# A change to a kernel

A Trainium2 kernel in raw Bass for eight cores. Each change is traced through the code before it is run; then its result is given, and at the end why.

## The inputs

From the reference program:

~~~python
kernel_name = 'mk_seq_preln_d1_jaxref_1024_676e24'
def setup_inputs(seed: int = 0):
    np.random.seed(seed)
    _w = jnp.asarray
    def _L0_attn_setup():
        import jax, jax.numpy as jnp
        import numpy as np
        key = jax.random.key(seed)
        k1, k2, k3 = jax.random.split(key, 3)
        B, S, D, N = (2, 2048, 1024, 16)
        H = D // N
        x = jax.random.normal(k1, (B, S, D), dtype=jnp.float32)
        W_qkv = jax.random.normal(k2, (N, D, 3 * H), dtype=jnp.float32) / np.sqrt(D).astype(np.float32)
        W_out = jax.random.normal(k3, (N, H, D), dtype=jnp.float32) / np.sqrt(D).astype(np.float32)
        return {'x': x, 'W_qkv': W_qkv, 'W_out': W_out}
    _L0_attn_in = _L0_attn_setup()
    def _L0_ffn_setup():
        import jax, jax.numpy as jnp
        import numpy as np
        B, S, D = (4, 2048, 1024)
        N_EXPERTS, EXPERT_SIZE = (16, 256)
        WIDTH = N_EXPERTS * EXPERT_SIZE
        key = jax.random.key(seed)
        k_x, k_w1, k_w2, k_g = jax.random.split(key, 4)
        x = jax.random.normal(k_x, (B, S, D), dtype=jnp.float32)
        w1 = jax.random.normal(k_w1, (D, WIDTH), dtype=jnp.float32) / np.sqrt(D).astype(np.float32)
        b1 = jnp.zeros((WIDTH,), dtype=jnp.float32)
        w2 = jax.random.normal(k_w2, (WIDTH, D), dtype=jnp.float32) / np.sqrt(WIDTH).astype(np.float32)
        b2 = jnp.zeros((D,), dtype=jnp.float32)
        return {'x': x, 'w1': w1, 'b1': b1, 'w2': w2, 'b2': b2}
    _L0_ffn_in = _L0_ffn_setup()
    _d = {
        "L0_attn_x": _L0_attn_in["x"],
        "L0_attn_W_qkv": _L0_attn_in["W_qkv"],
        "L0_attn_W_out": _L0_attn_in["W_out"],
        "L0_ffn_w1": _L0_ffn_in["w1"],
        "L0_ffn_b1": _L0_ffn_in["b1"],
        "L0_ffn_w2": _L0_ffn_in["w2"],
        "L0_ffn_b2": _L0_ffn_in["b2"],
    }
    _x0 = _d["L0_attn_x"]
    _d["L0_attn_x"] = jax.random.normal(jax.random.fold_in(jax.random.key(seed), 1), (8, 2048, 1024), dtype=_x0.dtype)
    del _x0
    return _d
~~~

## The kernel

This version passes the check below.

~~~python
import numpy as np
from contextlib import ExitStack
import concourse.bass as bass
import concourse.mybir as mybir
from concourse.bass_utils import run_bass_kernel_spmd
F32 = mybir.dt.float32
BF16 = mybir.dt.bfloat16
AF = mybir.ActivationFunctionType
ALU = mybir.AluOpType
AP = bass.AP
S = 2048
D = 1024
NH = 16
HD = 64
NPAIR = NH // 2
TC = 16
DC = 8
W1N = 4096
NWW = 32
TF = 512
NG = S // TF
EPS = 1e-5
NEG = -1e10
STEPS = [(qb, j) for qb in range(4) for j in range(4 * qb + 4)]
NST = len(STEPS)
NSTEP = NPAIR * NST
NP = 5
WLAG, FLAG = 4, 7
ORDER = """
    pffff pf pfp ff
    pppp pffff fpfpp pf pfpp ppp pfpp pffpf
    pfff fpfpp pffff ff pfpp pfpfp pfp pfff pp p pf pfpfp
    pfpp pfff ffpfppp pfff pfff pfpf pfp pfp pfpp pp pfp pfpfpf - pfpp pp pppp
""".split()
ORDER = [o.replace("-", "") for o in ORDER]
assert len(ORDER) == NST
FIRST = [sum(o.count("f") for o in ORDER[:i]) for i in range(NST + 1)]
assert FIRST[NST] == 64
def pv_steps():
    out, half = [], 0
    for n in range(NSTEP):
        for _ in range(ORDER[n % NST].count("p") if n > 0 else 0):
            if half < 2 * (n + 1):
                half += 1
                if half % 2 == 0:
                    out.append(n)
    return out + [NSTEP] * (NSTEP - len(out))
PV_STEP = pv_steps()
LAST = [n for n in range(NSTEP) if STEPS[n % NST][1] == 4 * STEPS[n % NST][0] + 3]
def step_cols(n):
    pair, si = divmod(n, NST)
    qb, j = STEPS[si]
    qlo = max(128 * j, 512 * qb)
    return pair, qb, j, qlo, 512 * (qb + 1) - qlo, qlo - 512 * qb
def is_last(n):
    qb, j = STEPS[n % NST]
    return j == 4 * qb + 3
def build_program():
    nc = bass.Bass("TRN2", target_bir_lowering=False)
    x_d = nc.dram_tensor("x", [S, D], F32, kind="ExternalInput")
    wqk_d = nc.dram_tensor("wqk", [NPAIR, 128, DC * 256], F32, kind="ExternalInput")
    wv_d = nc.dram_tensor("wv", [2, 128, DC * 512], F32, kind="ExternalInput")
    wout_d = nc.dram_tensor("wout", [NH, HD, D], F32, kind="ExternalInput")
    w1_d = nc.dram_tensor("w1", [D, W1N], F32, kind="ExternalInput")
    b1_d = nc.dram_tensor("b1", [128, NWW], F32, kind="ExternalInput")
    w2_d = nc.dram_tensor("w2", [W1N, D], F32, kind="ExternalInput")
    b2_d = nc.dram_tensor("b2", [1, D], F32, kind="ExternalInput")
    identf_d = nc.dram_tensor("identf", [128, 128], F32, kind="ExternalInput")
    maskd_d = nc.dram_tensor("maskd", [128, 256], F32, kind="ExternalInput")
    y_d = nc.dram_tensor("y", [S, D], F32, kind="ExternalOutput")
    w1b_d = nc.dram_tensor("w1b", [8, 128, DC * 512], BF16, kind="Internal")
    w2b_d = nc.dram_tensor("w2b", [128, NWW * D], BF16, kind="Internal")
    with ExitStack() as ctx:
        def sb(name, shape, dt):
            return ctx.enter_context(nc.sbuf_tensor(name, shape, dt))
        def sem(name):
            return ctx.enter_context(nc.semaphore(name))
        x_sb = sb("x_sb", [128, TC, D], F32)
        lnf_sb = sb("lnf_sb", [128, DC, S], BF16)
        wstage = sb("wstage", [128, 8, 1024], BF16)
        identb = sb("identb_sb", [128, 128], BF16)
        maskd = sb("maskd_sb", [128, 256], BF16)
        b1c_sb = sb("b1c_sb", [128, NWW], F32)
        ones_sb = sb("ones_sb", [128, 128], BF16)
        with nc.sbuf_tensor("wqk0_sb", [128, DC * 256], BF16) as wqk0_sb:
            pass
        b2_sb = sb("b2_sb", [128, D], F32)
        WBp_sb = sb("WBp_sb", [128, NPAIR, HD], F32)
        with nc.sbuf_tensor("lntm_sb", [128, 4, D], BF16) as lntm_sb:
            pass
        osc_sb = sb("osc_sb", [128, 2, 1024], F32)
        bst_sb = sb("bst_sb", [128, 2, 12], F32)
        bag_sb = sb("bag_sb", [128, 16, 2], F32)
        rsd_sb = sb("rsd_sb", [128, 16, 2], F32)
        r16_sb = sb("r16_sb", [128, 16], F32)
        cst_sb = sb("cst_sb", [128, 2], F32)
        actx = ExitStack()
        def asb(name, shape, dt):
            return actx.enter_context(nc.sbuf_tensor(name, shape, dt))
        v_all = asb("v_all", [128, TC, NPAIR, 192], BF16)
        qpair = asb("qpair", [128, 2, S], BF16)
        with nc.sbuf_tensor("k0_sb", [128, S], BF16):
            with nc.sbuf_tensor("wout_sb", [128, DC, D], BF16) as wout_sb:
                pass
        kpair = asb("kpair", [128, 2, S], BF16)
        p_sb = asb("p_sb", [128, NP, 1024], BF16)
        rec_sb = asb("rec_sb", [128, 512], F32)
        t_sb = asb("t_sb", [128, TC, 128], BF16)
        actx.close()
        w2hi_sb = sb("w2hi_sb", [128, 16, D], BF16)
        h1_sb = sb("h1_sb", [128, NWW, TF], BF16)
        lnf2_sb = sb("lnf2_sb", [128, 2, DC, TF], BF16)
        with nc.psum_tensor([128, 8, 1024], BF16) as arenab:
            pass
        arena = ctx.enter_context(nc.psum_tensor([128, 8, 512], F32))
        AR = 8 * 512
        def bankap(b, n=512, row0=0, rows=128):
            return AP(arena, row0 * AR + b * 512, [[AR, rows], [1, n]])
        def w2ap(ww, col):
            if ww < 16:
                return AP(lnf_sb, ww * D + col, [[16 * D, 128], [1, 512]])
            return AP(w2hi_sb, (ww - 16) * D + col, [[16 * D, 128], [1, 512]])
        def slotap(s, dims):
            return AP(wstage, s * 1024, [[8 * 1024, 128]] + dims)
        x_in = [sem(f"x_in{c}") for c in range(TC)]
        cst_in, mask_in, b1_in = sem("cst_in"), sem("mask_in"), sem("b1_in")
        wout_in = [sem(f"wout_in{i}") for i in range(4)]
        wv_in = [sem(f"wv_in{i}") for i in range(2)]
        wqk0_in = sem("wqk0_in")
        wqk_in = [sem(f"wqk_in{i}") for i in range(4)]
        w1_cast, w2_cast = sem("w1_cast"), sem("w2_cast")
        w1b_in = [sem(f"w1b_in{i}") for i in range(2)]
        w2b_in = [sem(f"w2b_in{i}") for i in range(4)]
        b2_in, y_out = sem("b2_in"), sem("y_out")
        pe_wb, pe_tp, pe_v, pe_qk = sem("pe_wb"), sem("pe_tp"), sem("pe_v"), sem("pe_qk")
        pe_s, pe_fh, pe_f = sem("pe_s"), sem("pe_fh"), sem("pe_f")
        pe_pvh, pe_pv = sem("pe_pvh"), sem("pe_pv")
        pe_f1, pe_f2 = sem("pe_f1"), sem("pe_f2")
        act_qk = sem("act_qk")
        act_rstd, act_lnf, act_v = sem("act_rstd"), sem("act_lnf"), sem("act_v")
        act_p = sem("act_p")
        act_k, act_oc = sem("act_k"), sem("act_oc")
        dve_init, dve_wb, dve_st = sem("dve_init"), sem("dve_wb"), sem("dve_st")
        dve_ln, dve_q = sem("dve_ln"), sem("dve_q")
        dve_oc, dve_t = sem("dve_oc"), sem("dve_t")
        dve_h1, dve_y = sem("dve_h1"), sem("dve_y")
        pool_b2, pool_ones = sem("pool_b2"), sem("pool_ones")
        def sync(e):
            for c in range(TC):
                e.dma_start(
                    x_sb[:, c, :], AP(x_d, c * 128 * D, [[D, 128], [1, D]])
                ).then_inc(x_in[c], 16)
            e.dma_start(b1c_sb[:, :], b1_d.ap()).then_inc(b1_in, 16)
            def w1_load(n):
                e.dma_start(
                    slotap(4 * (n % 2), [[1, DC * 512]]),
                    AP(w1b_d, (n % 8) * 128 * DC * 512, [[DC * 512, 128], [1, DC * 512]]),
                ).then_inc(w1b_in[n % 2], 16)
            e.wait_ge(w1_cast, 16 * 8)
            for n in range(2):
                e.wait_ge(pe_f, 24 + 4 * n)
                w1_load(n)
            e.wait_ge(w2_cast, 16 * 8)
            for i in range(4):
                if i == 2:
                    e.wait_ge(pe_pv, NSTEP)
                buf = lnf_sb if i < 2 else w2hi_sb
                e.dma_start(
                    AP(buf, (i % 2) * 8 * D, [[16 * D, 128], [1, 8 * D]]),
                    AP(w2b_d, i * 8 * D, [[NWW * D, 128], [1, 8 * D]]),
                ).then_inc(w2b_in[i], 16)
            for g in range(NG):
                for n in range(8 * g + 2, min(8 * g + 10, 8 * NG)):
                    e.wait_ge(pe_f1, 4 * (n - 2) + 4)
                    w1_load(n)
                for i in range(8 * g, 8 * g + 8):
                    e.wait_ge(dve_y, i + 1)
                    e.dma_start(
                        AP(y_d, (i // 2) * 128 * D + 512 * (i % 2), [[D, 128], [1, 512]]),
                        x_sb[:, i // 2, 512 * (i % 2):512 * (i % 2) + 512],
                    ).then_inc(y_out, 16)
            e.wait_ge(b1_in, 16)
            for c in range(TC):
                e.wait_ge(x_in[c], 16)
            for i in range(4):
                e.wait_ge(w2b_in[i], 16)
            for i in range(2):
                e.wait_ge(w1b_in[i], 16 * 16)
            e.wait_ge(y_out, 16 * 8 * NG)
        def gpsimd(e):
            e.dma_start(identb[:, :], identf_d.ap()).then_inc(cst_in, 16)
            e.dma_start(
                wqk0_sb[:, :], AP(wqk_d, 0, [[DC * 256, 128], [1, DC * 256]])
            ).then_inc(wqk0_in, 16)
            for h in range(2):
                if h == 1:
                    e.wait_ge(x_in[11], 16)
                    e.dma_start(maskd[:, :], maskd_d.ap()).then_inc(mask_in, 16)
                e.dma_start(
                    slotap(4 * h, [[1, DC * 512]]),
                    AP(wv_d, h * 128 * DC * 512, [[DC * 512, 128], [1, DC * 512]]),
                ).then_inc(wv_in[h], 16)
            e.wait_ge(x_in[TC - 1], 16)
            for k in range(4):
                e.dma_start(
                    wout_sb[:, 2 * k:2 * k + 2, :],
                    AP(wout_d, k * 256 * D, [[D, 128], [128 * D, 2], [1, D]]),
                ).then_inc(wout_in[k], 16)
            e.wait_ge(dve_ln, TC)
            e.memset(
                AP(v_all, 64, [[TC * NPAIR * 192, 128], [192, TC * NPAIR], [1, 64]]), 1.0
            ).then_inc(pool_ones)
            for n in range(1, NPAIR):
                if n <= 4:
                    e.wait_ge(pe_v, TC if n <= 2 else 2 * TC)
                else:
                    e.wait_ge(pe_f, 4 * (n - 4))
                e.dma_start(
                    slotap(2 * ((n - 1) % 4), [[1, DC * 256]]),
                    AP(wqk_d, n * 128 * DC * 256, [[DC * 256, 128], [1, DC * 256]]),
                ).then_inc(wqk_in[(n - 1) % 4], 16)
                if n == 4:
                    e.dma_start(b2_sb[:, :], AP(b2_d, 0, [[0, 128], [1, D]])).then_inc(b2_in, 16)
                if n >= 4:
                    for k in range(2 * n - 8, 2 * n - 6):
                        e.dma_start(
                            AP(w1b_d, k * 128 * DC * 512, [[DC * 512, 128], [512, DC], [1, 512]]),
                            AP(w1_d, 512 * k, [[W1N, 128], [128 * W1N, DC], [1, 512]]),
                        ).then_inc(w1_cast, 16)
                        e.dma_start(
                            AP(w2b_d, 4 * k * D, [[NWW * D, 128], [D, 4], [1, D]]),
                            AP(w2_d, 4 * k * 128 * D, [[D, 128], [128 * D, 4], [1, D]]),
                        ).then_inc(w2_cast, 16)
            e.wait_ge(b2_in, 16)
            for c in range(TC):
                e.wait_ge(dve_ln, TC + 4 * (c // 4) + 4)
                e.tensor_add(x_sb[:, c, :], x_sb[:, c, :], b2_sb[:, :]).then_inc(pool_b2)
            e.wait_ge(cst_in, 16)
            e.wait_ge(mask_in, 16)
            e.wait_ge(w1_cast, 16 * 8)
            e.wait_ge(w2_cast, 16 * 8)
            for i in range(4):
                e.wait_ge(wout_in[i], 16)
            e.wait_ge(wqk0_in, 16)
            for i in range(2):
                e.wait_ge(wv_in[i], 16)
            for i in range(4):
                e.wait_ge(wqk_in[i], 32 if i < 3 else 16)
        def tensor(e):
            def transposes(buf, bank):
                for dc in range(DC):
                    mm = e.transpose(
                        AP(arenab, bank * 1024 + dc * 128, [[2 * AR, 128], [1, 128]]),
                        lntm_sb[:, buf, dc * 128:(dc + 1) * 128], identb[:, :])
                mm.then_inc(pe_tp)
            def ln1_transposes(c):
                e.wait_ge(dve_ln, c + 1)
                if c >= 2:
                    e.wait_ge(act_lnf, c - 1)
                transposes(c % 4, c % 2)
            def v_half(u):
                h, c = divmod(u, TC)
                if c == 0:
                    e.wait_ge(wv_in[h], 16)
                if h == 0:
                    e.wait_ge(act_lnf, c + 1)
                if u >= 4:
                    e.wait_ge(act_v, u - 3)
                for dc in range(DC):
                    mm = e.matmul(
                        bankap(2 + u % 4),
                        lnf_sb[:, dc, c * 128:(c + 1) * 128],
                        AP(wstage, 4 * h * 1024 + dc * 512, [[8 * 1024, 128], [1, 512]]),
                        start=(dc == 0), stop=(dc == DC - 1),
                        skip_group_check=True)
                mm.then_inc(pe_v)
            def qk_first(m):
                ch, dc = divmod(m, DC)
                g, isk = ch // 2, ch % 2
                if m == 0:
                    e.wait_ge(wqk0_in, 16)
                if dc == 0:
                    e.wait_ge(act_lnf, 4 * g + 4)
                if dc == 0 and ch >= 2:
                    e.wait_ge(act_qk, ch - 1)
                mm = e.matmul(
                    bankap(6 + isk),
                    wqk0_sb[:, dc * 256 + isk * 128:dc * 256 + isk * 128 + 128],
                    lnf_sb[:, dc, g * 512:(g + 1) * 512],
                    start=(dc == 0), stop=(dc == DC - 1), skip_group_check=True)
                if dc == DC - 1:
                    mm.then_inc(pe_qk)
            def qk(pair, m):
                g, u = divmod(m, 16)
                turn, dc = u // 8, u % 8
                done = 4 * (pair - 1) + g
                if m == 0:
                    e.wait_ge(wqk_in[(pair - 1) % 4], 16 * ((pair - 1) // 4 + 1))
                if u == 0 and done == 0:
                    e.wait_ge(act_qk, 8)
                elif u == 0:
                    e.wait_ge(dve_q, done)
                    e.wait_ge(act_k, done)
                if u == 8:
                    e.wait_ge(pe_fh, done + 1)
                for isk in range(2):
                    r = 64 * (isk ^ turn)
                    mm = e.matmul(
                        bankap(6 + isk),
                        AP(wstage, r * 8192 + ((pair - 1) % 4) * 2048 + dc * 256 + isk * 128,
                           [[8 * 1024, 64], [1, 128]]),
                        lnf_sb[r:r + 64, dc, g * 512:(g + 1) * 512],
                        start=(u == 0), stop=(u == 15), skip_group_check=True)
                if u == 7:
                    mm.then_inc(pe_fh)
                if u == 15:
                    mm.then_inc(pe_f)
            def score(n):
                pair, qb, j, qlo, w, off = step_cols(n)
                pr, bank = pair % 2, 2 * (n % 2)
                if j == 0 and pair == 0:
                    e.wait_ge(act_qk, 2 * qb + 2)
                elif j == 0:
                    e.wait_ge(dve_q, 4 * (pair - 1) + qb + 1)
                    e.wait_ge(act_k, 4 * (pair - 1) + qb + 1)
                if n >= 2:
                    e.wait_ge(act_p, n - 1)
                for h in range(2):
                    mm = e.matmul(
                        AP(arena, (bank + h) * 512 + off, [[AR, 128], [1, w]]),
                        kpair[h * 64:(h + 1) * 64, pr, j * 128:(j + 1) * 128],
                        qpair[h * 64:(h + 1) * 64, pr, qlo:qlo + w],
                        start=True, stop=True, skip_group_check=True)
                if qlo == 128 * j:
                    if n == 0:
                        e.wait_ge(mask_in, 16)
                    for i in range(2):
                        for h in range(2):
                            mm = e.matmul(
                                AP(arena, (bank + h) * 512 + off + 64 * i, [[AR, 128], [1, 64]]),
                                maskd[h * 64:(h + 1) * 64, 128 * i:128 * i + 128],
                                identb[h * 64:(h + 1) * 64, h * 64:(h + 1) * 64],
                                start=False, stop=True, skip_group_check=True)
                mm.then_inc(pe_s)
            def pv(n, k):
                pair, qb, j, _, w, off = step_cols(n)
                turn = k ^ (n & 1)
                if k == 0:
                    e.wait_ge(act_p, n + 1)
                    if j == 0 and n > 0:
                        e.wait_ge(dve_oc, 4 * pair + qb)
                        e.wait_ge(act_oc, 4 * pair + qb)
                else:
                    e.wait_ge(pe_pvh, n + 1)
                for h in range(2):
                    r = 64 * (h ^ turn)
                    mm = e.matmul(
                        AP(arena, (4 + h) * 512 + off, [[AR, 128], [1, w]]),
                        v_all[r:r + 64, j, pair, 64 * h:64 * h + 128],
                        AP(p_sb, r * NP * 1024 + (n % NP) * 1024 + h * 512,
                           [[NP * 1024, 64], [1, w]]),
                        start=(j == 0 and k == 0), stop=(j == 4 * qb + 3 and k == 1),
                        skip_group_check=True)
                mm.then_inc(pe_pv if k else pe_pvh)
            e.wait_ge(cst_in, 16)
            for c in range(4):
                ln1_transposes(c)
            for m in range(16):
                qk_first(m)
            for u in range(3):
                v_half(u)
            for c in range(4, TC, 2):
                ln1_transposes(c)
                ln1_transposes(c + 1)
                v_half(c - 1)
                v_half(c)
                if c % 4 == 2:
                    for m in range(4 * (c - 2), 4 * (c - 2) + 16):
                        qk_first(m)
            v_half(TC - 1)
            e.wait_ge(dve_init, 1)
            for c in range(TC):
                if c == 12:
                    e.wait_ge(act_lnf, TC)
                    for kc in range(DC):
                        if kc % 2 == 0:
                            e.wait_ge(wout_in[kc // 2], 16)
                        for h in range(2):
                            mm = e.matmul(
                                bankap(h), ones_sb[:, 0:128],
                                wout_sb[:, kc, h * 512:(h + 1) * 512],
                                start=(kc == 0), stop=(kc == DC - 1), skip_group_check=True)
                    mm.then_inc(pe_wb)
                if c == TC - 1:
                    e.wait_ge(dve_wb, 1)
                    score(0)
                v_half(TC + c)
            e.wait_ge(act_v, 2 * TC - 2)
            score(1)
            e.wait_ge(act_v, 2 * TC)
            e.wait_ge(pool_ones, 1)
            half = 0
            for n in range(NSTEP):
                pair, si = divmod(n, NST)
                if n + 2 < NSTEP:
                    score(n + 2)
                m = FIRST[si]
                for what in ORDER[si]:
                    if what == "f":
                        if pair + 1 < NPAIR:
                            qk(pair + 1, m)
                        m += 1
                    elif n > 0 and half < 2 * (n + 1):
                        pv(half // 2, half % 2)
                        half += 1
            for half in range(half, 2 * NSTEP):
                pv(half // 2, half % 2)
            e.wait_ge(dve_oc, 4 * NPAIR)
            e.wait_ge(act_oc, 4 * NPAIR)
            for t in range(4):
                e.wait_ge(dve_ln, TC + t + 1)
                transposes(t, 4 + t)
            for g in range(NG):
                e.wait_ge(act_lnf, TC + 4 * g + 4)
                for ww in range(NWW):
                    n = NWW * g + ww
                    if ww % 4 == 0:
                        e.wait_ge(w1b_in[(n // 4) % 2], 16 * (n // 8 + 1))
                    if n >= 4:
                        e.wait_ge(dve_h1, n - 3)
                    for dc in range(DC):
                        mm = e.matmul(
                            bankap(ww % 4, TF),
                            AP(wstage, 4 * ((n // 4) % 2) * 1024 + dc * 512 + (ww % 4) * 128,
                               [[8 * 1024, 128], [1, 128]]),
                            lnf2_sb[:, g % 2, dc, :],
                            start=(dc == 0), stop=(dc == DC - 1), skip_group_check=True)
                    mm.then_inc(pe_f1)
                    if g + 1 < NG and ww in (16, 18, 20, 22):
                        t = (ww - 16) // 2
                        e.wait_ge(dve_ln, TC + 4 * (g + 1) + t + 1)
                        if t >= 2:
                            e.wait_ge(act_lnf, TC + 4 * (g + 1) + t - 1)
                        transposes(t, 4 + t % 2)
                for i in range(8 * g, 8 * g + 8):
                    c2, dh = (i // 2) % 4, i % 2
                    if i >= 2:
                        e.wait_ge(dve_y, i - 1)
                    for ww in range(NWW):
                        if i == 0 and ww % 8 == 0:
                            e.wait_ge(w2b_in[ww // 8], 16)
                        if i == 8 * g and ww >= 28:
                            e.wait_ge(dve_h1, NWW * g + ww + 1)
                        mm = e.matmul(
                            bankap(6 + dh), h1_sb[:, ww, 128 * c2:128 * c2 + 128],
                            w2ap(ww, 512 * dh),
                            start=(ww == 0), stop=(ww == NWW - 1), skip_group_check=True)
                    mm.then_inc(pe_f2)
        def scalar(e):
            def rstd(k, i0, n, st):
                e.wait_ge(dve_st, st)
                e.activation(
                    AP(rsd_sb, i0 * 2, [[32, 128], [2, n]]),
                    AP(bag_sb, i0 * 2 + 1, [[32, 128], [2, n]]),
                    AF.Ln, bias=cst_sb[:, 0:1])
                e.drain()
                e.activation(
                    AP(rsd_sb, i0 * 2 + 1, [[32, 128], [2, n]]),
                    AP(rsd_sb, i0 * 2, [[32, 128], [2, n]]),
                    AF.Exp, scale=-0.5).then_inc(act_rstd)
            def lnf_evict(idx, dst, bank):
                e.wait_ge(pe_tp, idx + 1)
                e.activation(
                    dst, AP(arenab, bank * 1024, [[2 * AR, 128], [128, 8], [1, 128]]),
                    AF.Identity).then_inc(act_lnf)
            def ln1_evict(c):
                lnf_evict(c, lnf_sb[:, :, c * 128:c * 128 + 128], c % 2)
            def v_evict(u):
                h, c = divmod(u, TC)
                e.wait_ge(pe_v, u + 1)
                e.activation(
                    AP(v_all, c * NPAIR * 192 + 4 * h * 192,
                       [[TC * NPAIR * 192, 128], [192, 4], [128, 2], [1, HD]]),
                    AP(arena, (2 + u % 4) * 512, [[AR, 128], [128, 4], [64, 2], [1, HD]]),
                    AF.Identity).then_inc(act_v)
            def qk_evict(ch):
                dst = kpair if ch % 2 else qpair
                g = ch // 2
                e.wait_ge(pe_qk, ch + 1)
                e.activation(
                    dst[:, 0, g * 512:(g + 1) * 512], bankap(6 + ch % 2), AF.Identity
                ).then_inc(act_qk)
            e.wait_ge(dve_init, 2)
            e.activation(cst_sb[:, 1:2], cst_sb[:, 0:1], AF.Ln)
            for i in range(2):
                rstd(i, 2 * i, 2, 2 * i + 2)
                ln1_evict(2 * i)
                ln1_evict(2 * i + 1)
            rstd(2, 4, 2, 6)
            qk_evict(0)
            qk_evict(1)
            for u in range(3):
                v_evict(u)
            for c in range(4, TC, 2):
                ln1_evict(c)
                ln1_evict(c + 1)
                v_evict(c - 1)
                if c + 2 < TC:
                    rstd(c // 2 + 1, c + 2, 2, c + 4)
                v_evict(c)
                if c % 4 == 2:
                    qk_evict((c - 2) // 2)
                    qk_evict((c - 2) // 2 + 1)
            v_evict(TC - 1)
            for c in range(TC):
                v_evict(TC + c)
            def k_evict(pair, g):
                e.wait_ge(pe_f, 4 * (pair - 1) + g + 1)
                e.activation(
                    kpair[:, pair % 2, g * 512:(g + 1) * 512], bankap(7), AF.Identity
                ).then_inc(act_k)
            def o_copy(ep):
                e.wait_ge(pe_pv, LAST[ep] + 1)
                if ep >= 2:
                    e.wait_ge(dve_t, ep - 1)
                e.activation(
                    osc_sb[:, ep % 2, 512:1024], bankap(5), AF.Identity).then_inc(act_oc)
            for n in range(NSTEP + 2):
                if n < NSTEP:
                    _, _, _, _, w, off = step_cols(n)
                    e.wait_ge(pe_s, n + 1)
                    if n >= NP:
                        e.wait_ge(pe_pv, n - NP + 1)
                    e.activation(
                        AP(p_sb, (n % NP) * 1024, [[NP * 1024, 128], [512, 2], [1, w]]),
                        AP(arena, 2 * (n % 2) * 512 + off, [[AR, 128], [512, 2], [1, w]]),
                        AF.Exp, scale=0.125).then_inc(act_p)
                for ep in range(4 * NPAIR):
                    if PV_STEP[LAST[ep]] == n - 1:
                        o_copy(ep)
                pair, si = divmod(n - 1, NST)
                if 0 <= pair < NPAIR - 1:
                    for g in range(FIRST[si] // 16, FIRST[si + 1] // 16):
                        k_evict(pair + 1, g)
            for g in range(NG):
                rstd(8 + g, 4 * (g % 2), 4, TC + 4 * g + 4)
                for t in range(4):
                    lnf_evict(
                        TC + 4 * g + t, lnf2_sb[:, g % 2, :, t * 128:t * 128 + 128],
                        4 + t if g == 0 else 4 + t % 2)
        def vector(e):
            def stats(src, idx):
                pb = idx % 2
                e.drain()
                e.bn_stats(bst_sb[:, pb, 0:6], x_sb[:, src, 0:512])
                e.bn_stats(bst_sb[:, pb, 6:12], x_sb[:, src, 512:1024])
                e.drain()
                e.bn_aggr(bag_sb[:, idx, :], bst_sb[:, pb, :]).then_inc(dve_st)
            def normalize(k, src, idx, buf, used):
                if used > 0:
                    e.wait_ge(pe_tp, used)
                e.drain()
                e.wait_ge(act_rstd, k + 1)
                e.tensor_scalar(
                    lntm_sb[:, buf, :], x_sb[:, src, :],
                    bag_sb[:, idx, 0:1], rsd_sb[:, idx, 1:2],
                    op0=ALU.subtract, op1=ALU.mult).then_inc(dve_ln)
            def q_evict(pair, g):
                e.wait_ge(pe_f, 4 * (pair - 1) + g + 1)
                e.tensor_copy(
                    qpair[:, pair % 2, g * 512:(g + 1) * 512], bankap(6)).then_inc(dve_q)
            def o_copy(ep):
                e.wait_ge(pe_pv, LAST[ep] + 1)
                e.tensor_copy(osc_sb[:, ep % 2, 0:512], bankap(4)).then_inc(dve_oc)
            def o_weights(ep):
                pair, qb = divmod(ep, 4)
                e.drain()
                e.wait_ge(act_oc, ep + 1)
                e.transpose(rec_sb[0:64, :], osc_sb[64:128, ep % 2, 0:512])
                e.transpose(rec_sb[64:128, :], osc_sb[0:64, ep % 2, 512:1024])
                e.drain()
                e.reciprocal(r16_sb[:, :], AP(rec_sb, 0, [[512, 128], [32, 16]]))
                e.drain()
                e.tensor_mul(
                    r16_sb[:, :], r16_sb[:, :],
                    AP(WBp_sb, pair * HD + 16 * qb, [[NPAIR * HD, 128], [1, 16]]))
                e.drain()
                e.transpose(rec_sb[:, :], AP(r16_sb, 0, [[16, 128], [1, 16], [0, 32]]))
            def o_finish(ep):
                pair, qb = divmod(ep, 4)
                e.drain()
                for h in range(2):
                    for par in range(2):
                        e.tensor_mul(
                            AP(t_sb, par * 64 * TC * 128 + h * 64 + 16 * qb,
                               [[TC * 128, 64], [128, TC], [1, 16]]),
                            AP(osc_sb, h * 64 * 2048 + (ep % 2) * 1024 + h * 512 + par,
                               [[2048, 64], [2, TC], [32, 16]]),
                            AP(rec_sb, h * 64 * 512 + par, [[512, 64], [2, TC], [32, 16]]))
                e.drain()
                xs = AP(x_sb, 128 * pair + 16 * qb, [[TC * D, 128], [D, TC], [64, 2], [1, 16]])
                e.tensor_add(
                    xs, xs,
                    AP(t_sb, 16 * qb, [[TC * 128, 128], [128, TC], [64, 2], [1, 16]]),
                ).then_inc(dve_t)
            e.memset(ones_sb[:, :], 1.0).then_inc(dve_init)
            e.memset(cst_sb[:, 0:1], EPS).then_inc(dve_init)
            for i in range(8):
                for c in (2 * i, 2 * i + 1):
                    e.wait_ge(x_in[c], 16)
                    stats(c, c)
                for c in (2 * i, 2 * i + 1):
                    normalize(i, c, c, c % 4, c - 3)
            e.wait_ge(pe_wb, 1)
            for h in range(2):
                cp = e.tensor_copy(
                    WBp_sb[64 * h:64 * h + 64, :, :],
                    AP(arena, 64 * h * AR + 64 * h, [[AR, 64], [128, NPAIR], [1, HD]]))
            cp.then_inc(dve_wb)
            for n in range(NSTEP + 8):
                pair, si = divmod(n, NST)
                for ep in range(4 * NPAIR):
                    if PV_STEP[LAST[ep]] == n:
                        o_copy(ep)
                if pair + 1 < NPAIR:
                    for g in range(FIRST[si] // 16, FIRST[si + 1] // 16):
                        q_evict(pair + 1, g)
                for ep in range(4 * NPAIR):
                    if PV_STEP[LAST[ep]] + WLAG == n:
                        o_weights(ep)
                    if PV_STEP[LAST[ep]] + FLAG == n:
                        o_finish(ep)
            for t in range(4):
                stats(t, t)
            for t in range(4):
                normalize(8, t, t, t, TC)
            e.wait_ge(b1_in, 16)
            for g in range(NG):
                i0 = 4 * ((g + 1) % 2)
                for ww in range(NWW):
                    e.wait_ge(pe_f1, NWW * g + ww + 1)
                    e.tensor_scalar(
                        h1_sb[:, ww, :], bankap(ww % 4, TF), b1c_sb[:, ww:ww + 1], 0.0,
                        op0=ALU.add, op1=ALU.max).then_inc(dve_h1)
                    if g + 1 < NG:
                        if ww in (1, 3, 5, 7):
                            t = ww // 2
                            stats(4 * (g + 1) + t, i0 + t)
                        if ww in (11, 12, 13, 14):
                            t = ww - 11
                            normalize(9 + g, 4 * (g + 1) + t, i0 + t, t, TC + 4 * g + 4)
                for i in range(8 * g, 8 * g + 8):
                    c, dh = i // 2, i % 2
                    e.wait_ge(pe_f2, i + 1)
                    if dh == 0:
                        e.wait_ge(pool_b2, c + 1)
                    e.tensor_add(
                        x_sb[:, c, 512 * dh:512 * dh + 512], bankap(6 + dh),
                        x_sb[:, c, 512 * dh:512 * dh + 512]).then_inc(dve_y)
        with nc.Block() as block:
            block.sync(sync)
            block.gpsimd(gpsimd)
            block.tensor(tensor)
            block.vector(vector)
            block.scalar(scalar)
    return nc
def kernel(L0_attn_x, L0_attn_W_qkv, L0_attn_W_out, L0_ffn_w1, L0_ffn_b1,
           L0_ffn_w2, L0_ffn_b2):
    x = np.ascontiguousarray(np.asarray(L0_attn_x, dtype=np.float32))
    wqkv = np.ascontiguousarray(np.asarray(L0_attn_W_qkv, dtype=np.float32))
    wqk = np.ascontiguousarray(
        wqkv[:, :, :128].reshape(NPAIR, 2, DC, 128, 2, HD).transpose(0, 3, 2, 4, 1, 5)
    ).reshape(NPAIR, 128, DC * 256)
    wv = np.ascontiguousarray(
        wqkv[:, :, 128:].reshape(2, NH // 2, DC, 128, HD).transpose(0, 3, 2, 1, 4)
    ).reshape(2, 128, DC * 512)
    wout = np.ascontiguousarray(np.asarray(L0_attn_W_out, dtype=np.float32))
    w1 = np.ascontiguousarray(np.asarray(L0_ffn_w1, dtype=np.float32))
    b1 = np.ascontiguousarray(np.asarray(L0_ffn_b1, dtype=np.float32).reshape(NWW, 128).T)
    w2 = np.ascontiguousarray(np.asarray(L0_ffn_w2, dtype=np.float32))
    b2 = np.ascontiguousarray(np.asarray(L0_ffn_b2, dtype=np.float32)).reshape(1, -1)
    identf = np.eye(128, dtype=np.float32)
    maskd = np.triu(np.full((128, 128), NEG, dtype=np.float32), 1).reshape(2, 64, 128)
    maskd = np.concatenate([np.concatenate([maskd[0], maskd[1]], axis=1)] * 2, axis=0)
    nc = build_program()
    in_maps = []
    for b in range(8):
        in_maps.append({
            "x": np.ascontiguousarray(x[b]),
            "wqk": wqk, "wv": wv, "wout": wout, "w1": w1, "b1": b1,
            "w2": w2, "b2": b2, "identf": identf, "maskd": maskd,
        })
    res = run_bass_kernel_spmd(nc, in_maps, core_ids=list(range(8)))
    out = np.stack([np.asarray(r["y"]) for r in res.results], axis=0)
    return out
~~~

## The check

Each version is built for the chip and then run in the instruction-level simulator with its race detector on. The run must end, and the outputs must be finite and agree with the reference within bounds. A version can fail by a data race, a semaphore race, a deadlock, NaN or inf, wrong values, a read of memory that it has not written, or a refusal by the build. The simulator fills memory that was never written with NaN and refuses most reads of bytes that still belong to an earlier tile.

## Change 1, to the kernel above

~~~diff
--- before.py
+++ after.py
@@ -26,6 +26,7 @@
 NSTEP = NPAIR * NST
 NP = 5
 WLAG, FLAG = 4, 7
+STATS0 = {14: (0, 0), 15: (1, 0), 16: (2, 0), 17: (3, 0), 18: (0, 1), 26: (1, 1), 27: (2, 1), 28: (3, 1)}
 ORDER = """
     pffff pf pfp ff
     pppp pffff fpfpp pf pfpp ppp pfpp pffpf
@@ -90,6 +91,7 @@
             pass
         osc_sb = sb("osc_sb", [128, 2, 1024], F32)
         bst_sb = sb("bst_sb", [128, 2, 12], F32)
+        bst0_sb = sb("bst0_sb", [128, 4, 18], F32)
         bag_sb = sb("bag_sb", [128, 16, 2], F32)
         rsd_sb = sb("rsd_sb", [128, 16, 2], F32)
         r16_sb = sb("r16_sb", [128, 16], F32)
@@ -586,23 +588,28 @@
                     AP(WBp_sb, pair * HD + 16 * qb, [[NPAIR * HD, 128], [1, 16]]))
                 e.drain()
                 e.transpose(rec_sb[:, :], AP(r16_sb, 0, [[16, 128], [1, 16], [0, 32]]))
-            def o_finish(ep):
+            def o_finish(ep, c0, nc_):
                 pair, qb = divmod(ep, 4)
                 e.drain()
                 for h in range(2):
                     for par in range(2):
                         e.tensor_mul(
-                            AP(t_sb, par * 64 * TC * 128 + h * 64 + 16 * qb,
-                               [[TC * 128, 64], [128, TC], [1, 16]]),
-                            AP(osc_sb, h * 64 * 2048 + (ep % 2) * 1024 + h * 512 + par,
-                               [[2048, 64], [2, TC], [32, 16]]),
-                            AP(rec_sb, h * 64 * 512 + par, [[512, 64], [2, TC], [32, 16]]))
-                e.drain()
-                xs = AP(x_sb, 128 * pair + 16 * qb, [[TC * D, 128], [D, TC], [64, 2], [1, 16]])
+                            AP(t_sb, par * 64 * TC * 128 + c0 * 128 + h * 64 + 16 * qb,
+                               [[TC * 128, 64], [128, nc_], [1, 16]]),
+                            AP(osc_sb, h * 64 * 2048 + (ep % 2) * 1024 + h * 512 + 2 * c0 + par,
+                               [[2048, 64], [2, nc_], [32, 16]]),
+                            AP(rec_sb, h * 64 * 512 + 2 * c0 + par,
+                               [[512, 64], [2, nc_], [32, 16]]))
+                e.drain()
+                xs = AP(x_sb, c0 * D + 128 * pair + 16 * qb,
+                        [[TC * D, 128], [D, nc_], [64, 2], [1, 16]])
                 e.tensor_add(
                     xs, xs,
-                    AP(t_sb, 16 * qb, [[TC * 128, 128], [128, TC], [64, 2], [1, 16]]),
+                    AP(t_sb, c0 * 128 + 16 * qb, [[TC * 128, 128], [128, nc_], [64, 2], [1, 16]]),
                 ).then_inc(dve_t)
+            def stats0(t, part):
+                lo, hi = ((0, 512), (512, 896), (896, D))[part]
+                e.bn_stats(bst0_sb[:, t, 6 * part:6 * part + 6], x_sb[:, t, lo:hi])
             e.memset(ones_sb[:, :], 1.0).then_inc(dve_init)
             e.memset(cst_sb[:, 0:1], EPS).then_inc(dve_init)
             for i in range(8):
@@ -628,12 +635,20 @@
                 for ep in range(4 * NPAIR):
                     if PV_STEP[LAST[ep]] + WLAG == n:
                         o_weights(ep)
-                    if PV_STEP[LAST[ep]] + FLAG == n:
-                        o_finish(ep)
+                    if PV_STEP[LAST[ep]] + FLAG == n and ep < 4 * NPAIR - 1:
+                        o_finish(ep, 0, TC)
+                if pair == NPAIR - 1 and si in STATS0:
+                    stats0(*STATS0[si])
+            o_finish(4 * NPAIR - 1, 0, 4)
+            e.drain()
             for t in range(4):
-                stats(t, t)
+                stats0(t, 2)
+            e.drain()
+            for t in range(4):
+                e.bn_aggr(bag_sb[:, t, :], bst0_sb[:, t, :]).then_inc(dve_st)
             for t in range(4):
                 normalize(8, t, t, t, TC)
+            o_finish(4 * NPAIR - 1, 4, TC - 4)
             e.wait_ge(b1_in, 16)
             for g in range(NG):
                 i0 = 4 * ((g + 1) % 2)
~~~

### Trace

1. The diff in order.
 - It adds the table `STATS0`, with eight (t, part) entries keyed by si.
 - It adds `bst0_sb` [128,4,18] F32, 288 bytes per partition, between `bst_sb` and `bag_sb`.
 - `o_finish` takes `c0, nc_`, which shift and shorten its APs on `t_sb`, `osc_sb`, `rec_sb` and `x_sb`. Each call increments `dve_t`.
 - `stats0(t, part)` runs `bn_stats` on columns 0:512, 512:896 or 896:1024.
 - In the step loop, `o_finish` of ep 31 is removed and the `stats0` calls are added.
 - After the loop come `o_finish(31, 0, 4)`, a drain, four part-2 stats, a drain, four `bn_aggr`, four `normalize`, and then `o_finish(31, 4, 12)`.

2. Does an early `stats0` read columns of x that are still being updated? The p counts of ORDER by row are 4, 20, 21 and 35, total 80. Step 0 skips one p, so after step n half = 80*pair + cum(si) - 1.
 - Ep 27 has LAST 279. Half is 559 after n=279 and 560 after n=280, so PV_STEP is 280 and `o_finish(27)` runs at n=287, pair 7 si 7.
 - The first `stats0` is at si 14 (n=294) and reads columns 0:512, which belong to pairs 0 to 3.
 - Part 1 starts at si 18 and reads 512:896, pairs 4 to 6, all finished by si 7.
 - Eps 28, 29 and 30 finish at n=292, 299 and 312. They write only from `128 * pair` = 896 upward.
 The columns are disjoint, and drains of several `o_finish` calls lie between. This closes.

3. Is every part of `bst0_sb` written before `bn_aggr`? Part 0 is written at si 14 to 17 for t=0..3. Part 1 is written at si 18, 26, 27 and 28. Part 2 is written after the loop for t=0..3. That fills 18 floats per t, with a drain before `bn_aggr`. The group sizes 512, 384 and 128 are unequal. The Trainium skill does not say how `bn_aggr` weights its groups. The six-value records take the same form as before, and nothing printed forbids three of them.

4. Semaphores. `dve_st` goes from 16 to 20 with the four `bn_aggr`, and `rstd(8, 0, 4, 20)` waits for 20. `dve_t` now ends at 33. ScalarE waits for `ep - 1`, at most 30 for ep 31, which eps 0 to 29 supply. `dve_ln` reaches 20 after the four normalizes. Pool then adds b2 to chunks 0..3, while the second `o_finish` writes chunks 4..15. Pool needs 24 for chunk 4, and those increments come from `normalize(9, ...)`, later on VectorE. No deadlock or x race appears.

5. Space, in bytes per partition.
 - x 65536, lnf 32768, wstage 16384, identb 256, maskd 512, b1c 128 and ones 256 sum to 115840.
 - b2 4096 gives 119936 and WBp 2048 gives 121984. osc 8192 gives 130176.
 - bst 96, bst0 288, bag 128, rsd 128, r16 64 and cst 8 give 130888.
 - The last region is 81920 (w2hi 32768, h1 32768, lnf2 16384), total 212808.
 The Trainium skill's page on SBUF leaves about 208 KiB after the descriptor scratch. The sum is just under, so it fits on the printed numbers. Padding to 32 bytes makes it 212832, still within about 208 KiB.

6. Does the delayed `o_finish(31, 4, 12)` read memory of the attention region that the FFN has begun to reuse? Offsets within the region are: v_all 0..49152, qpair to 57344, kpair to 65536, p_sb to 75776, rec_sb to 77824, t_sb to 81920. The later tenants are w2hi 0..32768, h1 to 65536, lnf2 slot 0 65536..73728 and slot 1 73728..81920. For g=0 ScalarE writes slot 0, which covers only p_sb. Slot 1 covers rec_sb and t_sb. It is written from idx 20 on, which needs `dve_ln` 21, from a normalize that follows the second `o_finish` and its drains. `rec_sb` and `t_sb` are therefore intact.

7. Does the same hold for `osc_sb`? The lines are `with nc.sbuf_tensor("lntm_sb", [128, 4, D], BF16) as lntm_sb: pass`, followed by `osc_sb = sb("osc_sb", [128, 2, 1024], F32)`. Lntm takes 4*1024*2 = 8192 bytes and is released at once. Osc takes 2*1024*4 = 8192 bytes at the same start, 121984. The two names share all their bytes.

8. VectorE's order after the loop, by hand.
 - `o_finish(31, 0, 4)` reads osc slot 31 % 2 = 1, floats 1024..2047, bytes 4096..8191 of the shared block. Its data is still the attention output from `o_copy(31)`.
 - `normalize(8, t, t, t, TC)` writes `lntm_sb[:, buf, :]` with buf=t. Buf 2 covers bytes 4096..6143 and buf 3 covers 6144..8191, on all 128 partitions.
 - `o_finish(31, 4, 12)` then reads `AP(osc_sb, h * 64 * 2048 + 1024 + h * 512 + 8 + par, [[2048, 64], [2, 12], [32, 16]])`. For h=0 the floats start at 1032+par, inside buf 2's bytes. For h=1 they start at 1544+par, inside buf 3's bytes.
 Every byte read was last written under `lntm_sb`. Nothing writes `osc_sb` between.

9. Could this be a data race instead? The writer and the reader are both VectorE instructions, and `o_finish` opens with `e.drain()` after the normalizes. The PE transposes only read lntm, and the new access is also a read. The order is fixed, so the overwrite happens on every schedule and no unordered pair exists here.

10. What would the arithmetic give if the read were allowed? Each F32 word is two bf16 normalized values, finite and around one in size. It stands where an unnormalized attention sum belonged. Chunks 4..15 of x, columns 944..959 and 1008..1023, would receive a wrong contribution, finite but misplaced. That effect comes after the read itself. The check refuses most reads of bytes that belong to another tile's data, and here osc is read while its bytes hold lntm's.

11. Weighing. The stats split, semaphores, space and the rec/t aliasing all close. The certain fault is the read of `osc_sb` slot 1 after `lntm_sb` buffers 2 and 3 have overwritten it. It is met on every schedule, in the first `tensor_mul` of the second `o_finish`. The forecast is a refused read of another tile's data. Wrong values are the second candidate, if the simulator lets the read through.

Verdict before the run: it reads memory that it has not written, or goes out of bounds (chance of passing: 4 in 100).

### Result

The version read memory that it had not written, or went out of bounds.

~~~text
RuntimeError: Attempt to read data for sbuf tensor osc_sb (id: 17) accessed memory that's potentially conflicting with
  - lntm_sb (line 90, 
~~~

## Trying a fix

Steps 7 and 8 found it: the refused tensor, `osc_sb`, and `lntm_sb` of line 90 share 8192 bytes, and `o_finish(4 * NPAIR - 1, 4, TC - 4)` reads them after the normalizes; the rest of the message is cut. All products must precede them; `t_sb` can carry them to the late add.

~~~diff
--- before.py
+++ after.py
@@ -589,5 +589,5 @@
                 e.drain()
                 e.transpose(rec_sb[:, :], AP(r16_sb, 0, [[16, 128], [1, 16], [0, 32]]))
-            def o_finish(ep, c0, nc_):
+            def o_products(ep):
                 pair, qb = divmod(ep, 4)
                 e.drain()
@@ -595,10 +595,11 @@
                     for par in range(2):
                         e.tensor_mul(
-                            AP(t_sb, par * 64 * TC * 128 + c0 * 128 + h * 64 + 16 * qb,
-                               [[TC * 128, 64], [128, nc_], [1, 16]]),
-                            AP(osc_sb, h * 64 * 2048 + (ep % 2) * 1024 + h * 512 + 2 * c0 + par,
-                               [[2048, 64], [2, nc_], [32, 16]]),
-                            AP(rec_sb, h * 64 * 512 + 2 * c0 + par,
-                               [[512, 64], [2, nc_], [32, 16]]))
+                            AP(t_sb, par * 64 * TC * 128 + h * 64 + 16 * qb,
+                               [[TC * 128, 64], [128, TC], [1, 16]]),
+                            AP(osc_sb, h * 64 * 2048 + (ep % 2) * 1024 + h * 512 + par,
+                               [[2048, 64], [2, TC], [32, 16]]),
+                            AP(rec_sb, h * 64 * 512 + par, [[512, 64], [2, TC], [32, 16]]))
+            def o_finish(ep, c0, nc_):
+                pair, qb = divmod(ep, 4)
                 e.drain()
                 xs = AP(x_sb, c0 * D + 128 * pair + 16 * qb,
@@ -637,7 +638,9 @@
                         o_weights(ep)
                     if PV_STEP[LAST[ep]] + FLAG == n and ep < 4 * NPAIR - 1:
+                        o_products(ep)
                         o_finish(ep, 0, TC)
                 if pair == NPAIR - 1 and si in STATS0:
                     stats0(*STATS0[si])
+            o_products(4 * NPAIR - 1)
             o_finish(4 * NPAIR - 1, 0, 4)
             e.drain()
~~~

Every read of `osc_sb` now precedes the normalizes, with drains between. The late add touches only `t_sb` and `x_sb`; `t_sb` stays whole until `lnf2_sb` slot 1 is written, which needs `dve_ln` 21. Space and counts are unchanged, `dve_t` still ending at 33. The remaining risk is a second fault: wrong values if `bn_aggr` mishandles groups of 512, 384 and 128. The records likely carry counts, so that risk weighs little. Chance of passing: 88 in 100.

The patched version passed the check.

The pass confirms that the products can be taken before the four normalizes and the add for chunks 4..15 left behind them. It cures the fault; it was not run on a chip. "All products must precede them" is too strong: slot 1 meets only buffers 2 and 3, so preceding `normalize(8, 2, 2, 2, TC)` would do. Given up is the deferral of the products of chunks 4..15, now ahead even of the part-2 stats and `bn_aggr`.

## Why change 1 failed

The deciding rule is that most reads under one name of bytes last written under another are refused, this `tensor_mul`'s among them; it comes from the message and the stated check. Before the change the whole `o_finish` of ep 31 came before the normalizes, so its products were taken while `osc_sb` still held attention output. A chip would be harmed too: by the code's order it would scale bf16 normalized values taken as fp32 and add them to chunks 4..15 of x (not run).

The trace in hindsight. Steps 7 and 8 decided it. Step 10 holds for the words themselves: each is two bf16 values read as one fp32, so its size and its finiteness follow the upper bf16, a normalized value; the product with `rec_sb` was not computed. One slip lies in step 2: it says that drains of "several `o_finish` calls" lie between. Between `o_finish(27)` at n=287 and the first `stats0` at n=294 there is one, `o_finish(28)` at n=292, together with the drains of `o_weights(28)` at n=289. Those are enough, so the slip does not touch the finding. The patched version settles the doubts of steps 3 and 5: three `bn_stats` records of 512, 384 and 128 columns agree within the check, and the 212808 bytes build. It also keeps the early `stats0` of step 2.

To carry over. When a read is moved later past writes to another tensor, compute the byte ranges of both names where the code overlays them through a released allocation, and check that the moved read still precedes the first write to the bytes it needs.
